# A change to a kernel

A Trainium2 kernel in Tile. Each change is traced through the code before it is run; then its result is given, and at the end why.

## The inputs

From the reference program:

~~~python
kernel_name = 'mk_macaron_d1_jaxref_r4_a65c74'
~~~

The reference program's inputs, by name, type and shape:

~~~text
L0_attn_x: float32 [8, 1024, 256]
L0_attn_gamma_h: float32 [256]
L0_attn_wq_h: float32 [256, 512]
L0_attn_wkv_h: float32 [256, 1024]
L0_attn_wo_h: float32 [512, 256]
L0_attn_ln_g: float32 [256]
L0_attn_ln_b: float32 [256]
L0_attn_wqkv_l: float32 [256, 1536]
L0_attn_wo_l: float32 [512, 256]
L0_attn_rt_q: float32 [256]
L0_attn_rt_kv: float32 [256]
L0_ffn_router_w: float32 [256, 8]
L0_ffn_router_b: float32 [8]
L0_ffn_W1: float32 [8, 256, 128]
L0_ffn_b1: float32 [8, 128]
L0_ffn_W2: float32 [8, 128, 256]
L0_ffn_b2: float32 [8, 256]
~~~

## The kernel

This version passes the check below. Parts that the changes do not touch are left out, as marked.

~~~python
import math
from bisect import insort
from contextlib import ExitStack
import concourse.bacc as bacc
import concourse.bass as bass
import concourse.tile as tile
from concourse import mybir
from concourse.bass import ts
from concourse.masks import make_identity
from concourse._compat import with_exitstack
from concourse.tensor_handle import Tile
F32 = mybir.dt.float32
BF16 = mybir.dt.bfloat16
F16 = mybir.dt.float16
I32 = mybir.dt.int32
AF = mybir.ActivationFunctionType
ALU = mybir.AluOpType
AX = mybir.AxisListType
PSUM = bass.MemoryType.PSUM
DRAM = bass.MemoryType.DRAM
# ... lines 21 to 23 left out
P = 128
B, N, D = 8, 1024, 256
NT = N // P
KD = D // P
E, FE = 8, 128
H, DH, W = 8, 64, 64
INNER = H * DH
KI = INNER // P
NSEL = 256
HALF = 512
# ... lines 34 to 45 stand in the diff
SIGNAL = {PE: 45, DVE: 26, ACT: 24, POOL: 24, DMA: 17}
SWITCH = 1295
AHEAD = 40
ROUNDS, MORE = 5, 1.15
RATE = 270.0
# ... lines 51 to 53 left out
def span(a):
    if not isinstance(a, bass.AP):
# ... lines 56 to 62 left out
    row = math.prod(t.shape[1:])
# ... lines 64 to 70 left out
class Op:
    def __init__(self, plan, engines, call, outs, ins, kind, **how):
        self.engines, self.call, self.kind, self.how = engines, call, kind, how
        self.outs, self.ins = outs, ins
        self.k, self.group, self.waits, self.made = len(plan.ops), None, (), None
        self.behind = None
        plan.ops.append(self)
    def cost(self, engine):
        kind, how = self.kind, self.how
        n = max(map(free, self.outs + [a for a in self.ins if a.shape[0] > 1]), default=1)
        psum = any(a.space == PSUM for a in self.ins)
        if kind == "numbers":
            return 700, 700
        if kind == "dma":
            return how["issue"], 0
        if engine == PE:
            return how["work"], 0
        if engine == ACT:
            if how.get("sums"):
                return 216 + n, 365 + n
            t = 71 + 0.84 * n + (0 if kind == "copy" else 100)
            return t, t + 100
        if engine == POOL:
            t = {"pow": 1610, "mult": 360 + 1.4 * n}.get(kind, 60 + 0.8 * n)
            return t, t + 45
        if kind == "bn_stats":
            return 330, 410
        if kind == "scalar_tensor_tensor" and not psum and not how.get("sums"):
            return 70 + 1.2 * n, 165 + 1.2 * n
        t = 70 + n * {"memset": 0.8, "copy": 1.04 if psum else 0.52}.get(kind, 1.04)
        if how.get("sums"):
            return t + 70, t + 145
        return t, t + 95
class Engine:
    def __init__(self, plan, name):
        self.plan, self.name = plan, name
    def __getattr__(self, method):
        def record(*args, **kw):
            issue = getattr(getattr(self.plan.nc, self.name), method)
            outs = [args[0]] if args else [kw["out"]]
            rest = list(args[1:]) + [v for k, v in kw.items() if k not in ("out", "accum_out")]
            how, kind = {}, method
            if kw.get("accum_out") is not None:
                outs.append(kw["accum_out"])
                how["sums"] = True
            rest += [a.ap for a in rest if isinstance(a, bass.IndirectOffsetOnAxis)]
            tensors = (bass.AP, Tile)
            outs = [a for a in outs if isinstance(a, tensors)]
            ins = [a for a in rest if isinstance(a, tensors)]
            engines = (self.name,)
            if "dma" in method:
                kind = "dma"
                here = [a for a in outs + ins[:1] if a.space != DRAM] or outs
                how["bytes"] = 4 * math.prod(here[0].shape)
# ... lines 125 to 132 stand in the diff
                op = kw.get("op")
                kind = {ALU.pow: "pow", ALU.mult: "mult"}.get(op, method)
            elif self.name == ACT and method == "activation":
                how["func"] = args[2]
            elif method in ("tensor_copy", "copy"):
                kind = "copy"
            op = Op(self.plan, engines, lambda _: issue(*args, **kw), outs, ins, kind, **how)
# ... lines 140 to 142 left out
    def work(method, out, ins, kw):
# ... lines 144 to 146 left out
        if ins[0].dtype in (BF16, F16):
# ... lines 148 to 153 left out
class Plan:
# ... lines 155 to 162 left out
    def pool(self, ctx, name, bufs, **where):
        made = ctx.enter_context(self.tc.tile_pool(name=name, bufs=1, **where))
# ... lines 165 to 167 left out
            def tile(shape, dtype, tag, name):
                if shared:
                    count[tag] = count.get(tag, -1) + 1
                    tag = f"{tag}.{count[tag] % bufs}"
                t = made.tile(shape, dtype, tag=tag, name=name)
                if shared:
                    self.tag[t.name] = tag
                return t
        return Pool
    def banked(self, ctx, name, bufs, **where):
        made = ctx.enter_context(self.tc.tile_pool(name=name, bufs=1, **where))
# ... lines 179 to 185 left out
        class Pool:
            @staticmethod
            def tile(shape, dtype, name):
                i = len(self.loose)
                self.loose.append((shape, dtype, name))
                if self.draft:
                    assert self.draft.loose[i] == self.loose[i]
                    return ready[i]
                t = make(shape, dtype, name, 0)
                self.tag[t.name] = i
                return t
        return Pool
    def copy(self, dst, src):
        nc = self.nc
# ... lines 200 to 205 stand in the diff
            return getattr(nc, engine).tensor_tensor(dst, dst, by, op=ALU.mult)
        return Op(self, (DVE, POOL), call, [dst], [dst, by], "mult")
    def count(self, dst, src):
        nc = self.nc
        def call(_):
            with nc.allow_low_precision(reason="whole numbers up to 8"):
                return nc.vector.tensor_reduce(dst, src, axis=AX.X, op=ALU.add)
        return Op(self, (DVE,), call, [dst], [src], "tensor_reduce")
    def numbers(self, index):
        nc, values = self.nc, []
        def call(_):
            made, got = nc.values_load_multi_w_load_instructions(
                index,
                engines=[SP],
                min_val=0,
                max_val=E - 1,
                skip_runtime_bounds_check_because="the experts' numbers are bounded on the chip",
            )
            values.extend(got)
            return made[0]
        o = Op(self, (DMA,), call, [], [index], "numbers")
        return o, values
    def fetch(self, dst, table, numbers, i):
        nc = self.nc
        read, values = numbers
        def call(_):
            return nc.sync.dma_start(
                out=dst,
                in_=table[bass.ds(values[i], 1), :, :].rearrange("e p c -> (e p) c"),
            )
        o = Op(
# ... lines 237 to 243 left out
            issue=550,
            lag=1600,
# ... lines 246 to 248 left out
    def edges(self):
        ops = self.ops
        seen, tiles = {}, {}
        before = [set() for _ in ops]
        for o in ops:
            mine = set()
# ... lines 255 to 270 left out
            before[o.k].update(q.k for q in o.waits)
# ... lines 272 to 305 left out
        after = [[] for _ in before]
# ... lines 307 to 310 left out
    def in_turn(self, before, result, bank_of):
        place = {k: i for i, (_, k, _) in enumerate(result)}
        before = [set(qs) for qs in before]
# ... lines 314 to 321 left out
    def schedule(self, before, after, rank):
# ... lines 323 to 331 left out
        table, array, lane, end = None, (128, 128), 0.0, 0.0
# ... lines 333 to 349 left out
        def next_of(e):
            best, looked = None, 0
            for r, k in waiting[e]:
                how = ops[k].how
# ... lines 354 to 427 left out
    def backward(self, before, result, length, bank_of):
        n = len(self.ops)
        before = self.in_turn(before, result, bank_of)
        after = self.turned(before)
        begin, engine = [0.0] * n, [None] * n
# ... lines 433 to 438 left out
        for k in range(n):
            if not missing[k]:
                insort(waiting[engine[k]], (-begin[k], -k))
# ... lines 442 to 451 left out
        for _ in range(n):
# ... lines 453 to 470 left out
    def order(self):
        before = self.edges()
        after = self.turned(before)
        this = best = self.schedule(before, after, range(len(self.ops)))
        for _ in range(ROUNDS):
            from_end = self.backward(before, *this[1:])
            this = self.schedule(before, after, [-t for t in from_end])
            best = min(best, this, key=lambda x: x[0])
        self.best = best
        self.opened = list(best[3].items())
        return [(k, e) for _, k, e in best[1]]
    def emit(self, order):
        tc = self.tc
        with tc.manual_schedule():
            for k, e in order:
# ... lines 486 to 488 left out
                for q in o.waits:
                    tc.add_manual_dep(o.made, q.made.name, SYNC, reason="what was sent is there")
# ... lines 491 to 498 left out
        order = draft.order()
# ... lines 500 to 522 left out
    order=None,
):
    cons = nc.pool(ctx, "cons", 1)
    one = nc.pool(ctx, "one", 1)
    two = nc.pool(ctx, "two", 2)
    three = nc.pool(ctx, "three", 3)
# ... lines 529 to 533 left out
    passing = nc.pool(ctx, "passing", 4, space=DRAM)
    h_a = [dram.tile([N, D], F32, tag=f"h_a{b}", name=f"h_a{b}") for b in range(B)]
    h_b = [dram.tile([N, D], F32, tag=f"h_b{b}", name=f"h_b{b}") for b in range(B)]
    wpk = dram.tile([E, P, WROW], F32, tag="wpk", name="wpk")
    def by_tile(src, b):
        return src[b].rearrange("(t p) d -> p t d", p=P)
# ... lines 540 to 543 left out
    x1_0 = one.tile([P, NT, D], F32, tag="x1", name="x1_0at")
# ... lines 545 to 585 left out
    nc.gpsimd.affine_select(
# ... lines 587 to 590 left out
        base=0,
        pattern=[[1, E], [-1, E]],
        channel_multiplier=0,
    )
    later = cons.tile([P, P], BF16, tag="later", name="later")
    nc.gpsimd.memset(later, 1.0)
    nc.gpsimd.affine_select(
# ... lines 598 to 601 left out
        base=0,
        pattern=[[1, P]],
        channel_multiplier=-1,
    )
    ones = cons.tile([P, 1], F32, tag="ones", name="ones")
    nc.gpsimd.memset(ones, 1.0)
    ones_b = cons.tile([P, P], BF16, tag="ones_b", name="ones_b")
    nc.gpsimd.memset(ones_b, 1.0)
    first = cons.tile([P, slots(MOST)], F32, tag="first", name="first")
    nc.gpsimd.iota(
        first,
        pattern=[[P, slots(MOST)]],
        base=0,
# ... lines 615 to 621 stand in the diff
        base=0,
        channel_multiplier=0,
        allow_small_or_imprecise_dtypes=True,
# ... lines 625 to 633 stand in the diff
            t,
            pattern=[[tiles, NT]],
            base=base,
# ... lines 637 to 643 stand in the diff
    for i in range(3):
        nc.sync.dma_start(out=b2_sb[32 * i : 32 * i + E, :], in_=b2).behind = first_loads[4]
        nc.gpsimd.iota(
            expert[32 * i : 32 * i + 32, :],
            pattern=[[0, 1]],
            base=0,
            channel_multiplier=1,
            allow_small_or_imprecise_dtypes=True,
        )
    all_sel = cons.tile([96, E], BF16, tag="all_sel", name="all_sel")
    nc.vector.tensor_scalar(all_sel, place_f[:96, :E], expert, None, op0=ALU.is_equal)
# ... lines 655 to 659 left out
        nc.vector.tensor_tensor(b2_sb, b2_sb, b2_part, op=ALU.subtract)
# ... lines 661 to 674 left out
    gam16 = cons.tile([P, KD], F32, tag="gam16", name="gam16")
    nc.vector.tensor_scalar_mul(gam16, gam_sb, D**0.5)
    evict = nc.copy
# ... lines 678 to 699 left out
    qT = one.tile([P, KI, N], F32, tag="qT", name="qT")
    light_done, written = [0], {}
    last_tiles, ended = [], [0]
    def sized(pool, shape, dtype, tag, name, most):
        t = pool.tile([shape[0], most], dtype, tag=tag, name=name)
        t = t[:, : math.prod(shape[1:])]
        return t if len(shape) == 2 else t.rearrange("p (a b) -> p a b", a=shape[1])
    def split(at, n):
        shape = list(at.shape)
        low = sized(one, shape, F32, "low", f"low_{n}", 2 * MOST * NT)
        high = sized(one, shape, F32, "high", f"high_{n}", 2 * MOST * NT)
        whole = sized(two, shape, I32, "cmp", f"whole_{n}", 512)
# ... lines 712 to 714 left out
        nc.vector.tensor_tensor(low, at, high, op=ALU.subtract)
        return high, low
    def who(dst, high, low, tiles, numbers, starts, stops, n):
        tiled = sized(two, [P, NT, tiles], F16, "cmp2", f"tiled_{n}", NT * slots(MOST))
        nc.vector.tensor_tensor(
            tiled,
            high.unsqueeze(2).to_broadcast([P, NT, tiles]),
            first[:, :tiles].unsqueeze(1).to_broadcast([P, NT, tiles]),
            op=ALU.is_equal,
        )
        nc.vector.tensor_tensor(
            tiled, tiled, numbers.unsqueeze(2).to_broadcast([P, NT, tiles]), op=ALU.mult
        )
        spot = two.tile([P, NT, P], F16, tag="cmp", name=f"spot_{n}")
        for t in range(NT):
            nc.vector.tensor_scalar(
                spot[:, t, :], place, low[:, t : t + 1], None, op0=ALU.is_equal
            )
        for t in range(NT):
            nc.tensor.matmul(
                dst,
                spot[:, t, :],
                tiled[:, t, :],
# ... lines 738 to 747 stand in the diff
        lg = small([P, T, E], "lg")
        rank = small([P, T, E], "erank")
        for i_b, b in enumerate(group):
            n = f"{b}f{f}"
            y = one.tile([P, NT, D], F32, tag="rows", name=f"rows_{n}")
            asked = nc.sync.dma_start(out=y, in_=by_tile(src, b))
            asked.waits = completed[b] if f else ()
            asked.behind = first_loads[9] if group == FIRST[0] and not f else None
            mv, rstd = yield from stats(y, n)
            ls = lg[:, ts(i_b, NT), :]
            for hf in range(2):
                yT = one.tile([P, KD, HALF], F32, tag="yTf", name=f"yTf_{n}_{hf}")
                for h in range(2):
                    pt = bank(f"pt_{n}_{hf}_{h}")
                    for i in range(2):
                        t = 4 * hf + 2 * h + i
                        normalise(y[:, t, :], y[:, t, :], mv, rstd, t)
                        for k in range(KD):
# ... lines 766 to 772 stand in the diff
                yield
            better(ls, rank[:, ts(i_b, NT), :], NT, n)
            yield
        chosen = sized(two, [P, T, E], BF16, "cmp", f"chosen_{g}", 1024)
        nc.vector.tensor_scalar(chosen, rank, 2.0, None, op0=ALU.is_lt)
        pc = bank(f"pc_{g}")
        flat = chosen.rearrange("p t e -> p (t e)")
        nc.tensor.matmul(pc[:, : E * T], later, flat, start=True, stop=True)
        nc.tensor.matmul(pc[:, E * T : 2 * E * T], ones_b, flat, start=True, stop=True)
        cnt = sized(two, [P, E, T], F32, "cmp", f"cnt_{g}", 512)
        nc.vector.tensor_copy(cnt, pc[:, E * T : 2 * E * T].rearrange("p (t e) -> p e t", e=E))
# ... lines 784 to 793 left out
        nc.vector.tensor_reduce(tot, cnt, axis=AX.X, op=ALU.add)
# ... lines 795 to 804 left out
        nc.vector.tensor_tensor(off, off, upto[:, :, T - 1], op=ALU.subtract)
        nc.vector.tensor_tensor(upto, upto, cnt, op=ALU.subtract)
        nc.vector.tensor_tensor(
            upto, upto, off.unsqueeze(2).to_broadcast([P, E, T]), op=ALU.add
        )
        slot = small([P, T, E], "slot")
        nc.vector.tensor_tensor(
            slot,
            pc[:, : E * T].rearrange("p (t e) -> p t e", e=E),
            upto.rearrange("p e t -> p t e"),
            op=ALU.add,
# ... lines 816 to 822 stand in the diff
            nc.vector.tensor_scalar(mine, rank, float(c), None, op0=ALU.is_equal)
            nc.vector.tensor_tensor(took, mine, slot, op=ALU.mult)
            nc.vector.tensor_reduce(at_f[:, c, :], took, axis=AX.X, op=ALU.add)
            nc.vector.tensor_tensor(took, mine, lg, op=ALU.mult)
# ... lines 827 to 839 stand in the diff
        places = [(i_b, c) for i_b in range(many) for c in range(2)]
        for i_b, c in places:
            who(
                pw[:, :NS],
# ... lines 844 to 856 stand in the diff
            cmp,
            end.unsqueeze(1).to_broadcast([P, NS, E]),
            first[:, :NS].unsqueeze(2).to_broadcast([P, NS, E]),
            op=ALU.is_le,
        )
        te = sized(two, [P, NS], F32, "cmp2", f"te_{g}", NT * slots(MOST) // 2)
        nc.vector.tensor_reduce(te, cmp, axis=AX.X, op=ALU.add)
        nc.vector.tensor_scalar_min(te, te, float(E - 1))
        te_i = sized(two, [1, NS], I32, f"te_i_{f}", f"te_i_{g}", slots(MOST))
        nc.vector.tensor_copy(te_i, te[0:1, :])
# ... lines 867 to 889 stand in the diff
                        None,
                        rows_of,
                        bass.IndirectOffsetOnAxis(
                            ap=token[:, q + j + i : q + j + i + 1], axis=0
                        ),
                        bounds_check=many * N - 1,
                    )
                    w = wpool.tile([P, WROW], F32, tag="wt", name=f"wt_{m}_{i}")
                    nc.fetch(w, wpk, numbers, j + i)
                    wt.append(w)
                pt = bank(f"pt_{m}")
# ... lines 901 to 906 stand in the diff
                )
                for i in range(two_of):
                    for k in range(KD):
                        nc.tensor.matmul(
                            ph[:, j + i, :],
                            wt[j + i][:, ts(k, FE)],
# ... lines 913 to 915 left out
                        )
            act = two.tile([P, 4, P], F32, tag="act", name=f"act_{n}_{q}")
            for i in range(here):
                nc.scalar.activation(act[:, i, :], ph[:, i, :], AF.Gelu, bias=wt[i][:, WROW - 1 : WROW])
# ... lines 920 to 926 stand in the diff
                    nc.tensor.matmul(
                        po[:, ts(i, D)],
                        sel[:, s : s + 1].to_broadcast([96, P]),
                        b2_s,
# ... lines 931 to 933 left out
                    nc.tensor.matmul(
                        po[:, ts(i, D)],
                        act[:, j + i, :],
                        wt[j + i][:, KD * FE : KD * FE + D],
                        start=False,
# ... lines 939 to 952 stand in the diff
        gt = two.tile([P, tiles, E, E], F32, tag="cmp", name=f"gt_{n}")
        eq = two.tile([P, tiles, E, E], F32, tag="cmp", name=f"eq_{n}")
        nc.vector.tensor_tensor(gt, other, mine, op=ALU.is_gt)
        nc.vector.tensor_tensor(eq, other, mine, op=ALU.is_equal)
        nc.vector.tensor_tensor(
            eq, eq, lower.unsqueeze(1).to_broadcast([P, tiles, E, E]), op=ALU.mult
        )
        nc.vector.tensor_tensor(gt, gt, eq, op=ALU.add)
        nc.vector.tensor_reduce(rank, gt, axis=AX.X, op=ALU.add)
    def logits(dst, yT, tiles, n):
# ... lines 963 to 978 left out
    def softmax(best, name_of):
        e = name_of("gexp")
        nc.vector.tensor_tensor(e, best[1], best[0], op=ALU.subtract)
        ex = name_of("gex")
        nc.gpsimd.tensor_tensor(ex, econst.to_broadcast([P, e.shape[1]]), e, op=ALU.pow)
        gate = name_of("gate0"), name_of("gate1")
        nc.vector.tensor_scalar(e, ex, 1.0, 2.0, op0=ALU.add, op1=ALU.mult)
        nc.vector.reciprocal(gate[0], e)
        nc.vector.tensor_tensor(gate[1], gate[0], ex, op=ALU.mult)
        return gate
    def dense(rows_of, weights, n, yT=None):
# ... lines 990 to 1015 left out
        mine, best = [], []
        both = two.tile([P, 3, m, E], F32, tag="cmp", name=f"mine_{n}")
# ... lines 1018 to 1023 left out
        gate = softmax(best, lambda tag: sized(one, [P, m], F32, tag, f"{tag}_{n}", MOST * NT))
# ... lines 1025 to 1031 left out
        for e in range(E):
            ph = pexp.tile([P, 4, P], F32, tag="ph", name=f"ph_{n}_{e}")
            flat = ph.rearrange("p i c -> p (i c)")[:, : m * P]
# ... lines 1035 to 1046 left out
            for j in range(0, m, 2):
                po = bank(f"po_{n}_{e}_{j}")
# ... lines 1049 to 1063 left out
                for i in range(2):
                    nc.vector.scalar_tensor_tensor(
                        rows_of[j + i],
                        po[:, ts(i, D)],
                        weight[:, j + i, e : e + 1],
                        rows_of[j + i],
                        op0=ALU.mult,
# ... lines 1071 to 1097 stand in the diff
        nc.vector.tensor_reduce(
            nmax.rearrange("p (c j) -> p c j", c=2),
            sim.rearrange("p j c k -> p c j k"),
            axis=AX.X,
            op=ALU.max,
# ... lines 1103 to 1106 left out
        asum = three.tile([P, 4], F32, tag="asum", name=f"asum_{n}")
        for c in range(2):
            for j in range(2):
                i = 2 * c + j
                nc.scalar.activation(
# ... lines 1112 to 1114 left out
                    bias=nmax[:, i : i + 1],
# ... lines 1116 to 1125 left out
        at = three.tile([P, 4, P], F32, tag="at", name=f"at_{n}")
# ... lines 1127 to 1193 left out
    def values_light(a, vside, t, g, loT, n):
        at = keys_first(a, OWN, f"{n}_{g}_0")
# ... lines 1196 to 1213 left out
        for c in range(2):
            for w in beside:
                for j in range(2):
# ... lines 1217 to 1221 left out
                    else:
                        vs = v[r, t + 2 * w - 1, hh : hh + DH]
                    nc.tensor.matmul(
                        pav[r, q : q + W],
                        vs,
                        bt[r, c, w * W : (w + 1) * W],
                        start=False,
                        stop=(c == 1 and w == beside[-1]),
                    )
# ... lines 1231 to 1245 stand in the diff
        for t in range(NT):
            normalise(x1[:, t, :], x1[:, t, :], mv, rstd, t)
            if t % 4 == 3:
                yield
        rstd2 = two.tile([P, NT], F32, tag="rstd2", name=f"rstd2_{n}")
        nc.vector.tensor_tensor(rstd2, rstd, rstd, op=ALU.mult)
        nc.vector.tensor_tensor(rstd2, rstd2, mv[:, :, 1], op=ALU.mult)
        nc.vector.tensor_scalar_add(rstd2, rstd2, EPS)
        nc.gpsimd.tensor_tensor(rstd2, rstd2, mhalf, op=ALU.pow)
        assert not xTs
        xT = one.tile([P, KD, N], F32, tag="xT", name=f"xT_{n}")
        for hf in range(2):
            for h in (2 * hf, 2 * hf + 1):
                pt = bank(f"pt_{n}_{h}")
                for i in range(2):
                    t = 2 * h + i
                    y = two.tile([P, D], F32, tag="y", name=f"y_{n}_{t}")
                    nc.vector.tensor_scalar_mul(y, x1[:, t, :], rstd2[:, t : t + 1])
# ... lines 1264 to 1276 stand in the diff
        sc = two.tile([P, 2, NT], F32, tag="sc", name=f"sc_{n}")
        for t in range(NT):
            for r in range(2):
                junk = two.tile([P, D], F32, tag="y", name=f"junk_{n}_{t}_{r}")
                nc.vector.scalar_tensor_tensor(
                    junk,
                    x1[:, t, :],
                    1.0,
                    rt_sb[:, r, :],
                    op0=ALU.mult,
# ... lines 1287 to 1316 left out
        for i in range(8):
            if i == 4:
                nc.vector.tensor_tensor(left, left, behind, op=ALU.add)
            over = two.tile([P, 1024], BF16, tag="cmp", name=f"over_{n}_{i}")[:, : 30 * NT]
# ... lines 1321 to 1327 left out
            many = one.tile([P, 30], BF16, tag="many", name=f"many_{n}_{i}")
# ... lines 1329 to 1353 left out
        flat = taken.rearrange("p r i t -> p (r i t)")
        nc.tensor.matmul(pc_of(pr, 0), later, flat, start=True, stop=True)
        nc.tensor.matmul(pc_of(pr, 1), ones_b, flat, start=True, stop=True)
# ... lines 1357 to 1381 left out
        nc.vector.scalar_tensor_tensor(
            place_of, place_of, -2.0 * NSEL, flat, op0=ALU.add, op1=ALU.mult
# ... lines 1384 to 1386 left out
        nc.vector.scalar_tensor_tensor(
            rank, place_of[:, :, 0], 2.0 * NSEL, place_of[:, :, 1], op0=ALU.add, op1=ALU.add
        )
        high, low = split(rank, n)
# ... lines 1391 to 1397 stand in the diff
    def heavy(b, chosen, spread):
        n = f"{b}at"
        token = chosen[b]
        hbuf = one.tile([P, 4096], F32, tag="hbuf", name=f"hbuf_{n}")
        zT = hbuf[:, :1024].rearrange("p (r k c) -> p r k c", r=2, k=KD)
        hqT = hbuf[:, 1024:2048].rearrange("p (c q) -> p c q", c=KI)
        hkT = hbuf[:, 2048:3072].rearrange("p (c q) -> p c q", c=KI)
        hv = hbuf[:, 3072:4096].rearrange("p (c i) -> p c i", c=2)
        best = []
        for r in range(2):
            rows_r = hbuf[:, 3072 + 2 * D * r : 3072 + 2 * D * (r + 1)]
            rows_r = rows_r.rearrange("p (c d) -> p c d", c=2)
            for c in range(2):
                nc.gpsimd.indirect_dma_start(
# ... lines 1412 to 1415 left out
                    bounds_check=N - 1,
# ... lines 1417 to 1429 left out
        for r in range(2):
            rows_r = best[r]
            for c in range(2):
                normalise(rows_r[:, c, :], rows_r[:, c, :], mv[:, 2 * r : 2 * r + 2, :], rn[:, 2 * r : 2 * r + 2], c)
            pz = bank(f"pz_{n}_{r}")
            for k in range(KD):
                for c in range(2):
                    nc.tensor.transpose(
# ... lines 1438 to 1446 stand in the diff
            for k in range(KD):
                nc.tensor.matmul(
                    pq[:, :NSEL],
                    wq_sb[:, k, ts(c, P)],
                    zT[:, 0, k, :],
# ... lines 1452 to 1458 stand in the diff
                    pk[:, :NSEL],
                    wkv_sb[:, k, ts(c, P)],
                    zT[:, 1, k, :],
# ... lines 1462 to 1468 stand in the diff
            for k in range(KD):
                nc.tensor.matmul(
                    pv,
                    zT[:, 1, k, ts(jc, P)],
# ... lines 1473 to 1476 left out
            evict(hv[:, jc, :], pv)
        yield
        results = []
# ... lines 1480 to 1503 left out
    def project(b, xTs, hf):
# ... lines 1505 to 1519 left out
        for c in range(KI):
            pk = bank(f"lk_{n}_{c}_{hf}")
# ... lines 1522 to 1529 left out
            evict(kT[:, c, ts(hf, HALF)], pk)
            yield
            pq = bank(f"lq_{n}_{c}_{hf}")
            for k in range(KD):
                nc.tensor.matmul(
                    pq,
                    wqkv_sb[:, k, ts(c, P)],
                    xT[:, k, ts(hf, HALF)],
# ... lines 1538 to 1544 stand in the diff
                    del xTs[b]
            yield
    def light(b):
        n = f"{b}at"
        has, sides = {}, {}
        last_rows_of = []
        if b == B - 1:
            t = one.tile([P, NT, D], F32, tag="x1", name="x1_last")
# ... lines 1553 to 1555 left out
        def prepare(t):
            ha = three.tile([P, D], F32, tag="ha", name=f"ha_{n}_{t}")
            nc.sync.dma_start(out=ha, in_=by_tile(h_a, b)[:, t, :]).waits = completed.get(b, ())
# ... lines 1559 to 1568 left out
        def finish(t, loT):
            po = bank(f"lo_{n}_{t}")
# ... lines 1571 to 1587 left out
        for t in range(NT):
            loT = two.tile([P, KI, P], F32, tag="loT", name=f"loT_{n}_l{t}")
            for g in range(2):
                assert written[0] == b and (t < 3 or written[1] == b)
                a = scores_light(t, g, f"{n}l{t}")
                if waiting is not None:
# ... lines 1594 to 1607 left out
    def add_heavy(b, h):
        n = f"{b}at"
        sent = []
        for qt in range(2):
            o = nc.gpsimd.indirect_dma_start(
# ... lines 1613 to 1616 left out
                bounds_check=N - 1,
                compute_op=ALU.add,
# ... lines 1619 to 1621 left out
        completed[b] = sent
    def first_dense():
        tiles = [x1_0[:, t, :] for t in range(NT)]
        for hf in range(2):
            yT = qT[:, :KD, ts(hf, HALF)]
            yield from dense(tiles[4 * hf : 4 * hf + 4], experts_0, f"0f0_{hf}", yT)
    def last_dense(c, last_weights):
# ... lines 1629 to 1631 left out
        yield from dense(last_tiles[2 * c : 2 * c + 2], last_weights, f"7f1_{c}")
        for t in (2 * c, 2 * c + 1):
            nc.sync.dma_start(out=by_tile(out, B - 1)[:, t, :], in_=last_tiles[t])
        yield
    routed, results = ({}, {}), ({}, {})
    xTs, chosen, spread, completed = {}, {}, {}, {}
    def first_rows(group):
        return rows(0, x, group, routed[0])
    def first_experts(group):
# ... lines 1641 to 1647 stand in the diff
    def project_of(b, hf):
        if b < B:
            yield from project(b, xTs, hf)
    def last_rows(group):
        return rows(1, h_b, group, routed[1])
    def last_experts(group):
# ... lines 1654 to 1660 stand in the diff
        yield
    def steps(group):
        return 5 * len(group) + 4, -(-slots(len(group)) // 4)
    sides = []
    for group in FIRST:
        a, z = steps(group)
        at = group[0] - 2
        if group == FIRST[0]:
            sides.append((first_rows(group), a, -2.15, -1.7))
            sides.append((first_experts(group), z, -1.3, -0.3))
# ... lines 1671 to 1674 left out
    for group in LAST:
# ... lines 1676 to 1683 left out
        at = b - 0.28 if b in EARLY else b
# ... lines 1685 to 1692 left out
        at = B - 1 + (4 * c + 5) / 17
# ... lines 1694 to 1698 left out
    for _, _, stage in sorted(order_of, key=lambda o: o[:2]):
        next(stage, None)
    assert all(next(stage, None) is None for stage, _, _, _ in sides)
    if order:
        nc.emit(order)
def kernel(**inputs):
# ... lines 1705 to 1712 left out
    at = {k[len("L0_attn_") :]: v for k, v in inputs.items() if k.startswith("L0_attn_")}
# ... lines 1714 to 1734 left out
    for name, a in given.items():
        a = np.ascontiguousarray(a)
        arrays[f"in_{name}"] = a
        args.append(
            nc.dram_tensor(f"in_{name}", a.shape, mybir.dt.from_np(a.dtype), kind="ExternalInput").ap()
        )
    args.append(nc.dram_tensor("out_x", (B, N, D), F32, kind="ExternalOutput").ap())
# ... lines 1742 to 1745 left out
~~~

## The check

Each version is built for the chip and then run in the instruction-level simulator with its race detector on. The run must end, and the outputs must be finite and agree with the reference within bounds. A version can fail by a data race, a semaphore race, a deadlock, NaN or inf, wrong values, a read of memory that it has not written, or a refusal by the build. The simulator fills memory that was never written with NaN and refuses most reads of bytes that still belong to an earlier tile. Tile gives a tile its slot at its first write; tiles of one tag take their slots in the order in which the code first writes them, while other ready work may be reordered; a deadlock over slots is found when the kernel is built. The race detector takes semaphore waits and drains, with what follows from them, as order. Queue order serves between TensorE's matmuls and transposes, except in the row-tile case below; on another engine it does not order a compute instruction's write after an earlier compute instruction's read, whatever the distance. It also counts as data races, when nothing orders them, two engines on one PSUM bank and 32-partition quadrant, reads included; two matmuls from different row tiles of one tiling mode into one bank and quadrant; and two Pool instructions in which different Q7 cores both read or both write the same 16 partitions, the cores being counted from each operand's start partition. A wait on an engine's compute instruction covers its earlier compute instructions. Most reads of SBUF or PSUM bytes last written under another tensor's name are refused, padding included.

## Change 1, to the kernel above

~~~diff
--- before.py
+++ after.py
@@ -34,12 +34,13 @@
 EPS = 1e-5
 MASKED = -(2.0**100)
 FIRST = ((1,), (2, 3), (4, 5), (6, 7))
-LAST = ((0, 1), (2, 3), (4, 5), (6,))
+LAST = ((0, 1), (2, 3), (4,), (5,), (6,))
 EARLY = (7,)
 MOST = max(map(len, FIRST + LAST))
 def slots(many):
     return (many * 2 * N + E * (P - 1)) // P
 WROW = KD * FE + D + 1
+YROW = D + 2
 PE, DVE, ACT, POOL, DMA = "tensor", "vector", "scalar", "gpsimd", "sync"
 ENGINES = (PE, DVE, ACT, POOL, DMA)
 LATE, LATE_DMA = 150, 500
@@ -125,8 +126,9 @@
                 how["issue"] = 660 if here[0].shape[-1] <= DH else 440
                 how["lag"] = 1450
                 if self.name == POOL:
-                    how["issue"] = 1890 if kw.get("compute_op") else 1300
-                    how["lag"] = 4400 if kw.get("compute_op") else 2700
+                    adds = kw.get("compute_op") or kw.get("accum_op")
+                    how["issue"] = 1890 if adds else 1300
+                    how["lag"] = 4400 if adds else 2700
             elif self.name == PE:
                 how.update(self.work(method, outs[0], ins, kw))
             elif self.name == POOL:
@@ -200,6 +202,18 @@
         def call(engine):
             return nc.vector.tensor_copy(dst, src) if engine == DVE else nc.scalar.copy(dst, src)
         return Op(self, (DVE, ACT), call, [dst], [src], "copy")
+    def affine(self, dst, src, by, plus=None):
+        nc = self.nc
+        def call(engine):
+            if engine == DVE and plus is not None:
+                return nc.vector.tensor_scalar(dst, src, by, plus, op0=ALU.mult, op1=ALU.add)
+            if engine == DVE:
+                return nc.vector.tensor_scalar_mul(dst, src, by)
+            if plus is not None:
+                return nc.scalar.activation(dst, src, AF.Identity, bias=plus, scale=by)
+            return nc.scalar.mul(dst, src, by)
+        ins = [a for a in (src, by, plus) if isinstance(a, (bass.AP, Tile))]
+        return Op(self, (DVE, ACT), call, [dst], ins, "affine")
     def scale(self, dst, by):
         nc = self.nc
         def call(engine):
@@ -615,7 +629,7 @@
         channel_multiplier=0,
         allow_small_or_imprecise_dtypes=True,
     )
-    place_f = two.tile([P, D], F32, tag="o", name="place_f")[:, :P]
+    place_f = two.tile([P, D], F32, tag="yp", name="place_f")[:, :P]
     nc.gpsimd.iota(
         place_f,
         pattern=[[1, P]],
@@ -625,9 +639,9 @@
     )
     place = cons.tile([P, P], F16, tag="place", name="place")
     nc.vector.tensor_copy(place, place_f)
-    by_row = cons.tile([P, NT], F32, tag="by_row", name="by_row")
+    by_row = cons.tile([P, MOST * NT], F32, tag="by_row", name="by_row")
     by_part = cons.tile([P, MOST * NT], F32, tag="by_part", name="by_part")
-    for t, tiles, parts, base in [(by_row, P, 1, 0)] + [
+    for t, tiles, parts, base in [(by_row[:, ts(i, NT)], P, 1, i * N) for i in range(MOST)] + [
         (by_part[:, ts(i, NT)], 1, NT, i * N) for i in range(MOST)
     ]:
         nc.gpsimd.iota(
@@ -637,7 +651,21 @@
             channel_multiplier=parts,
             allow_small_or_imprecise_dtypes=True,
         )
-    b2_sb = two.tile([P, D], F32, tag="o", name="b2_sb")[:96, :]
+    signed = []
+    for f, t in enumerate((by_part, by_row)):
+        both = cons.tile([P, 2, MOST * NT], F32, tag=f"signed{f}", name=f"signed{f}")
+        nc.vector.tensor_scalar_add(both[:, 0], t, 1.0)
+        nc.vector.tensor_scalar_mul(both[:, 1], both[:, 0], -1.0)
+        signed.append(both)
+    dummy = cons.tile([P, 1], F32, tag="dummy", name="dummy")
+    nc.gpsimd.iota(
+        dummy,
+        pattern=[[0, 1]],
+        base=0,
+        channel_multiplier=1,
+        allow_small_or_imprecise_dtypes=True,
+    )
+    b2_sb = two.tile([P, D], F32, tag="yp", name="b2_sb")[:96, :]
     nc.vector.memset(b2_sb, 0.0)
     expert = cons.tile([96, 1], F32, tag="expert", name="expert")
     nc.gpsimd.memset(expert, -1.0)
@@ -738,10 +766,13 @@
                 start=(starts and t == 0),
                 stop=(stops and t == NT - 1),
             )
+    def placed(t, i, f):
+        t = t[ts(i, N), :]
+        return t.rearrange("(t p) d -> p t d" if f else "(p t) d -> p t d", t=NT)
     def rows(f, src, group, routed):
         many, g = len(group), f"{group[0]}f{f}"
         NS, T = slots(many), many * NT
-        ys = passing.tile([MOST * N, D], F32, tag=f"y{f}", name=f"y_{g}")[: many * N, :]
+        ys = passing.tile([MOST * N, YROW], F32, tag=f"y{f}", name=f"y_{g}")[: many * N, :]
         def small(shape, name, dtype=F32, pool=one):
             most = math.prod(shape[1:]) * MOST // many if T in shape else shape[1]
             return sized(pool, shape, dtype, name, f"{name}_{g}", most)
@@ -766,7 +797,7 @@
                             nc.tensor.transpose(pt[:, ts(2 * k + i, P)], y[:, t, ts(k, P)], ident)
                     evict(yT[:, :, ts(h, 2 * P)], pt.rearrange("p (k c) -> p k c", k=KD))
                 nc.sync.dma_start(
-                    out=ys[ts(i_b, N), :].rearrange("(p t) d -> p t d", t=NT)[:, ts(hf, 4), :],
+                    out=placed(ys, i_b, f)[:, ts(hf, 4), :D],
                     in_=y[:, ts(hf, 4), :],
                 )
                 logits(ls[:, ts(hf, 4), :], yT, 4, f"{n}_{hf}")
@@ -816,7 +847,7 @@
         )
         yield
         at_f = small([P, 2, T], "at_f")
-        at, best = small([P, 2, T], f"at_{f}", I32, (two, three)[f]), []
+        best = []
         for c in range(2):
             both = two.tile([P, 2, T, E], F32, tag="cmp", name=f"mine_{g}_{c}")
             mine, took = both[:, 0], both[:, 1]
@@ -827,13 +858,16 @@
             l = small([P, T], f"best{c}")
             nc.vector.tensor_reduce(l, took, axis=AX.X, op=ALU.add)
             best.append(l)
-        nc.vector.tensor_copy(at, at_f)
+        both = small([P, T, 2], "gates")
         gate = softmax(
             best,
-            lambda tag: small(
-                [P, T], *((f"{tag}_{f}", F32, (two, three)[f]) if tag[:4] == "gate" else (tag,))
-            ),
-        )
+            lambda tag: both[:, :, int(tag[4])] if tag[:4] == "gate" else small([P, T], tag),
+        )
+        for i_b in range(many):
+            nc.sync.dma_start(
+                out=placed(ys, i_b, f)[:, :, D:],
+                in_=both[:, ts(i_b, NT), :],
+            )
         high, low = split(at_f, g)
         yield
         pw = bank(f"pw_{g}")
@@ -844,13 +878,36 @@
                 high[:, c, ts(i_b, NT)],
                 low[:, c, ts(i_b, NT)],
                 NS,
-                by_part[:, ts(i_b, NT)],
+                signed[f][:, c, ts(i_b, NT)],
                 (i_b, c) == places[0],
                 (i_b, c) == places[-1],
                 f"{g}_{i_b}_{c}",
             )
         token = sized(two, [P, NS], I32, f"token_{f}", f"token_{g}", slots(MOST))
-        nc.vector.tensor_copy(token, pw[:, :NS])
+        goal = sized(two, [P, NS], I32, f"goal_{f}", f"goal_{g}", slots(MOST))
+        pick = sized(two, [P, 2, NS], F32, f"pick_{f}", f"pick_{g}", 2 * slots(MOST))
+        whose = sized(two, [P, NS], F32, "cmp2", f"whose_{g}", NT * slots(MOST) // 2)
+        row = sized(two, [P, NS], F32, "cmp2", f"row_{g}", NT * slots(MOST) // 2)
+        nc.vector.tensor_copy(row, pw[:, :NS])
+        for i, op in enumerate((ALU.is_ge, ALU.is_lt)):
+            nc.vector.tensor_scalar(pick[:, i], row, 0.0, None, op0=op)
+        nc.vector.scalar_tensor_tensor(whose, row, -1.0, row, op0=ALU.mult, op1=ALU.max)
+        nc.vector.tensor_scalar_add(whose, whose, -1.0)
+        nc.vector.tensor_scalar(row, whose, 0.0, None, op0=ALU.max)
+        nc.vector.tensor_copy(token, row)
+        nc.vector.scalar_tensor_tensor(
+            row, pick[:, 1], float(many * N), whose, op0=ALU.mult, op1=ALU.add
+        )
+        nc.vector.tensor_scalar(
+            whose, whose, 0.0, float(2 * many * N + 1), op0=ALU.is_lt, op1=ALU.mult
+        )
+        nc.vector.tensor_tensor(row, row, whose, op=ALU.add)
+        nc.vector.tensor_scalar(whose, whose, 0.0, None, op0=ALU.is_gt)
+        spare = sized(two, [P, NS], F32, "cmp", f"spare_{g}", 512)
+        nc.vector.tensor_scalar(spare, first[:, :NS], dummy, None, op0=ALU.add)
+        nc.vector.tensor_tensor(spare, spare, whose, op=ALU.mult)
+        nc.vector.tensor_tensor(row, row, spare, op=ALU.add)
+        nc.vector.tensor_copy(goal, row)
         yield
         cmp = two.tile([P, NS, E], F32, tag="cmp", name=f"ends_{g}")
         nc.vector.tensor_tensor(
@@ -867,23 +924,23 @@
         sel = sized(two, [96, NS], BF16, f"sel_{f}", f"sel_{g}", slots(MOST))
         nc.vector.tensor_scalar(sel, te[:96, :], expert, None, op0=ALU.is_equal)
         for i_b, b in enumerate(group):
-            here = ts(i_b, NT)
-            routed[b] = (at[:, :, here], [a[:, here] for a in gate], te_i, sel, ys, token)
+            routed[b] = (goal, pick, te_i, sel, ys, token)
         yield
     def experts(f, group, routed, results):
         many, n = len(group), f"{group[0]}f{f}"
         NS = slots(many)
-        _, _, te_i, sel, rows_of, token = routed[group[0]]
-        ys = passing.tile([slots(MOST) * P, D], F32, tag=f"ys{f}", name=f"ys_{n}")[: NS * P, :]
+        goal, pick, te_i, sel, rows_of, token = routed[group[0]]
+        size = 2 * many * N + NS * P
+        ys = passing.tile([2 * MOST * N + slots(MOST) * P, D], F32, tag=f"ys{f}", name=f"ys_{n}")[:size, :]
         for q in range(0, NS, 4):
             here = min(4, NS - q)
-            wt = []
+            wt, gate = [], []
             numbers = nc.numbers(te_i[0:1, q : q + here])
             ph = pexp.tile([P, 4, P], F32, tag="ph", name=f"ph_{n}_{q}")
             for j in range(0, here, 2):
                 m = f"{n}_{q}_{j}"
                 two_of = min(2, here - j)
-                xp = three.tile([P, 2, D], F32, tag="xp", name=f"xp_{m}")
+                xp = three.tile([P, 2, YROW], F32, tag="xp", name=f"xp_{m}")
                 for i in range(two_of):
                     nc.gpsimd.indirect_dma_start(
                         xp[:, i, :],
@@ -901,6 +958,17 @@
                 for i in range(two_of):
                     for k in range(KD):
                         nc.tensor.transpose(pt[:, ts(2 * i + k, P)], xp[:, i, ts(k, P)], ident)
+                mine = three.tile([P, 2, 2], F32, tag="mine", name=f"mine_{m}")[:, :two_of]
+                nc.vector.tensor_tensor(
+                    mine,
+                    xp[:, :two_of, D:],
+                    pick[:, :, q + j : q + j + two_of].rearrange("p c s -> p s c"),
+                    op=ALU.mult,
+                )
+                gate.append(three.tile([P, 2], F32, tag="gate", name=f"gate_{m}"))
+                nc.vector.tensor_tensor(
+                    gate[-1][:, :two_of], mine[:, :, 0], mine[:, :, 1], op=ALU.add
+                )
                 xT = two.tile([P, 2, KD, P], F32, tag="xTe", name=f"xTe_{m}")
                 evict(
                     xT[:, :two_of].rearrange("p i k c -> p (i k c)"), pt[:, : two_of * D]
@@ -920,7 +988,6 @@
             for j in range(0, here, 2):
                 m = f"{n}_{q}_{j}"
                 two_of = min(2, here - j)
-                r0 = (q + j) * P
                 po = bank(f"po_{m}")
                 for i in range(two_of):
                     s = q + j + i
@@ -939,14 +1006,20 @@
                         stop=True,
                     )
                 yp = two.tile([P, 2, D], F32, tag="yp", name=f"yp_{m}")
-                evict(yp[:, :two_of].rearrange("p i d -> p (i d)"), po[:, : two_of * D])
-                nc.sync.dma_start(
-                    out=ys[r0 : r0 + two_of * P, :].rearrange("(i p) d -> p i d", p=P),
-                    in_=yp[:, :two_of, :],
-                )
+                for i in range(two_of):
+                    s = q + j + i
+                    nc.affine(yp[:, i, :], po[:, ts(i, D)], gate[j // 2][:, i : i + 1])
+                    o = nc.gpsimd.indirect_dma_start(
+                        ys,
+                        bass.IndirectOffsetOnAxis(ap=goal[:, s : s + 1], axis=0),
+                        yp[:, i, :],
+                        None,
+                        bounds_check=size - 1,
+                    )
+                    o.group = f"sent_{n}"
             yield
-        for b in group:
-            results[b] = (ys, NS * P)
+        for i, b in enumerate(group):
+            results[b] = [ys[ts(c * many + i, N), :] for c in range(2)]
     def better(ls, rank, tiles, n):
         mine = ls.unsqueeze(3).to_broadcast([P, tiles, E, E])
         other = ls.unsqueeze(2).to_broadcast([P, tiles, E, E])
@@ -1071,27 +1144,19 @@
                         op1=ALU.add,
                     )
             yield
-    def combine(dst, routed, results, t, n):
-        (at, gate), (ys, size) = routed[:2], results
-        for c in range(2):
-            col = slice(t, t + 1)
-            got = three.tile([P, D], F32, tag="got", name=f"got{c}_{n}_{t}")
-            nc.gpsimd.indirect_dma_start(
-                got,
-                None,
-                ys,
-                bass.IndirectOffsetOnAxis(ap=at[:, c, col], axis=0),
-                bounds_check=size - 1,
-            )
-            nc.vector.scalar_tensor_tensor(
-                dst, got, gate[c][:, col], dst, op0=ALU.mult, op1=ALU.add
-            )
-    def last(b, routed, results):
-        for t in range(NT):
-            o = two.tile([P, D], F32, tag="o", name=f"o_{b}_{t}")
-            nc.sync.dma_start(out=o, in_=by_tile(h_b, b)[:, t, :]).waits = completed[b]
-            combine(o, routed[b], results[b], t, f"{b}o")
-            nc.sync.dma_start(out=by_tile(out, b)[:, t, :], in_=o)
+    def adding(dst, table):
+        return nc.gpsimd.dma_start(out=dst, in_=table, accum_op=ALU.add, max_dma_last_dim=4 * HALF)
+    def last(b, results):
+        whole = lambda t: t.rearrange("(p t) d -> p (t d)", p=P)
+        o = nc.sync.dma_start(out=whole(out[b]), in_=whole(h_b[b]))
+        o.waits = completed[b]
+        yield
+        for table in results[b]:
+            before = o
+            o = adding(whole(out[b]), whole(table))
+            o.waits = (before,)
+            yield
+        for _ in range(NT - 3):
             yield
     def soften(sim, keys, n):
         nmax = three.tile([P, 4], F32, tag="nmax", name=f"nmax_{n}")
@@ -1231,15 +1296,16 @@
         evict(loT[:, ts(g, 2), :].rearrange("p c q -> p (c q)"), pav[:, : 2 * P])
     def pc_of(pr, i):
         return pr[:, ts(i, 4 * NT)]
-    def front(b, routed, results, xTs, chosen):
+    def front(b, results, xTs, chosen):
         n = f"{b}at"
         x1 = x1_0
         if b:
             x1 = one.tile([P, NT, D], F32, tag="x1", name=f"x1_{n}")
             nc.sync.dma_start(out=x1, in_=by_tile(x, b))
         for t in range(NT):
-            if b:
-                combine(x1[:, t, :], routed[b], results[b], t, n)
+            if b and t < 2:
+                flat = lambda a: a.rearrange("p t d -> p (t d)")
+                adding(flat(x1), flat(results[b][t].rearrange("(p t) d -> p t d", t=NT)))
             yield
         nc.sync.dma_start(out=by_tile(h_a, b), in_=x1)
         mv, rstd = yield from stats(x1, f"{n}a")
@@ -1264,13 +1330,11 @@
                     for k in range(KD):
                         nc.tensor.transpose(pt[:, ts(2 * k + i, P)], y[:, ts(k, P)], ident)
                 for k in range(KD):
-                    nc.vector.tensor_scalar(
+                    nc.affine(
                         xT[:, k, ts(h, 2 * P)],
                         pt[:, ts(k, 2 * P)],
                         lng_sb[:, k : k + 1],
                         lnb_sb[:, k : k + 1],
-                        op0=ALU.mult,
-                        op1=ALU.add,
                     )
             yield
         xTs[b] = xT
@@ -1391,7 +1455,7 @@
         token = two.tile([P, 2, 2], I32, tag="best", name=f"best_i_{n}")
         for r in range(2):
             pw = bank(f"pw_{n}_{r}")
-            who(pw[:, :2], high[:, r, :], low[:, r, :], 2, by_row, True, True, f"{n}_{r}")
+            who(pw[:, :2], high[:, r, :], low[:, r, :], 2, by_row[:, :NT], True, True, f"{n}_{r}")
             nc.vector.tensor_copy(token[:, r, :], pw[:, :2])
             yield
         chosen[b] = token
@@ -1438,9 +1502,7 @@
                         pz[:, ts(2 * k + c, P)], rows_r[:, c, ts(k, P)], ident
                     )
             for k in range(KD):
-                nc.vector.tensor_scalar_mul(
-                    zT[:, r, k, :], pz[:, ts(k, NSEL)], gam16[:, k : k + 1]
-                )
+                nc.affine(zT[:, r, k, :], pz[:, ts(k, NSEL)], gam16[:, k : k + 1])
         yield
         for c in range(KI):
             pq = bank(f"pq_{n}_{c}")
@@ -1452,7 +1514,7 @@
                     start=(k == 0),
                     stop=(k == KD - 1),
                 )
-            nc.scalar.mul(hqT[:, c, :], pq[:, :NSEL], DH**-0.5)
+            nc.affine(hqT[:, c, :], pq[:, :NSEL], DH**-0.5)
             pk = bank(f"pk_{n}_{c}")
             for k in range(KD):
                 nc.tensor.matmul(
@@ -1462,7 +1524,7 @@
                     start=(k == 0),
                     stop=(k == KD - 1),
                 )
-            nc.vector.tensor_copy(hkT[:, c, :], pk[:, :NSEL])
+            evict(hkT[:, c, :], pk[:, :NSEL])
         yield
         for jc in range(2):
             pv = bank(f"pv_{n}_{jc}")
@@ -1538,7 +1600,7 @@
                     start=(k == 0),
                     stop=(k == KD - 1),
                 )
-            nc.scalar.mul(qT[:, c, ts(hf, HALF)], pq, DH**-0.5)
+            nc.affine(qT[:, c, ts(hf, HALF)], pq, DH**-0.5)
             if c == KI - 1:
                 written[hf] = b
                 if hf == 1:
@@ -1641,7 +1703,7 @@
         yield from experts(0, group, routed[0], results[0])
     def front_of(b):
         if b < B:
-            yield from front(b, routed[0], results[0], xTs, chosen)
+            yield from front(b, results[0], xTs, chosen)
     def heavy_of(b):
         if b < B:
             yield from heavy(b, chosen, spread)
@@ -1654,7 +1716,7 @@
         yield from experts(1, group, routed[1], results[1])
     def last_sum(b):
         if b >= 0:
-            yield from last(b, routed[1], results[1])
+            yield from last(b, results[1])
     def attention_loads():
         for t, src in attention_weights:
             in_line(t, src)
~~~

### Trace

1. Hunks in order.
   - `LAST` splits (4, 5) into (4,), (5,). `YROW = 258` is new. The DMA cost also looks at `accum_op`.
   - `affine` is added, on DVE or ACT. `place_f` and `b2_sb` move from tag `o` to `yp`.
   - `by_row` widens to `MOST * NT`. `signed` and `dummy` are new constants.
   - `placed` is new. The `y{f}` DRAM table gets 258 columns. `at` goes away, and `gates` is stored and sent by DMA.
   - `who` gets signed numbers. `goal`, `pick`, `whose`, `row` and `spare` are new, and `routed` changes form.
   - `experts` gathers 258 columns, forms `mine` and `gate`, scales `po` into `yp`, and scatters to `ys`.
   - `combine` goes. `adding` and a new `last` come in. `front` adds with two DMAs. `xT`, `zT`, `hqT`, `hkT` and `qT` may take either engine.

2. `MOST`, `slots`. `MOST` stays 2. `slots(2)` = (4096+1016)//128 = 39 and `slots(1)` = 3064//128 = 23. One-batch groups already exist in both lists, so T = 8 shapes are not new. `small([P, T, 2], "gates")` has most = 16·2·2//2 = 32, or 8·2·2//1 = 32: one size.

3. Numbering. For f = 0, `placed` puts tile element (p, t) at row 8p+t, and `by_part` has step 1 and multiplier NT = 8, giving 8p+t. For f = 1, `placed` gives 128t+p, and `by_row` has step P and multiplier 1, giving 128t+p. Bases i·1024 match `ts(i, N)`. `signed = (by_part, by_row)` is indexed by f in the same order. Closed.

4. Does the F16 `tiled` hold the signed numbers? The largest is 2047+1 = 2048, and fp16 is exact for whole numbers up to 2048. `spot` is 0 or 1 and the sum is fp32 in PSUM. A slot belongs to one (token, choice), so the sum over all `places` has one nonzero term. Closed.

5. Decoding, for many = 2.
   - Row +1 (token 0, choice 0): pick = (1, 0), whose = 0, token 0, goal 0.
   - Row -2048: pick = (0, 1), `max(2048, -2048)` = 2048, whose = 2047, token 2047, goal 2048+2047 = 4095.
   - Row 0 (an empty slot): pick = (1, 0), whose = -1, token max(-1, 0) = 0. `row` = -1, plus 4097 = 4096, plus `first[s] + p` = 128s+p.
   - The last one is 4096+38·128+127 = 9087, and `size - 1` = 4096+4992-1 = 9087. In bounds, and no two scatters name one row.
   - The in-place forms go element by element at equal addresses. `dummy` is an fp32 [P, 1] scalar, written by the iota.

6. Rotating tags. `whose` and `row` take the two `cmp2` slots and `row` is written first. Each slot is its own tag `cmp2.k` in a pool of `bufs=1`, so the order between the two does not matter. `te` takes the next `cmp2` slot, `whose`'s, after its last read in the `spare` multiply. `spare` is 2048 bytes on `cmp`, whose tiles already reach that size. No cycle.

7. Are all 258 columns of a gathered row written? `[:, ts(hf, 4), :D]` for hf = 0 and 1 covers 0..255 of all eight t. `placed(...)[:, :, D:]` gets `both[:, ts(i_b, NT), :]`, shape [P, 8, 2], for each batch. `softmax` writes `both[:, :, 0]` by the reciprocal and `both[:, :, 1]` by the multiply, through `int(tag[4])`. "gexp" and "gex" fail the test `tag[:4] == "gate"` and go to `small`. The lambda is called after `both` is rebound. The gather index is at most many·N-1. Closed.

8. Gates in `experts`. `xp[:, :two_of, D:]` is [P, two_of, 2], and `pick` rearranged to "p s c" matches. For choice 1, pick (0, 1) selects column 257 = gate 1. For the last q of 39 slots, here = 3, so j = 2 has two_of = 1 and reads `[:, :1]` only. Two `gate` tiles per q out of three slots: the fourth reuses the first, whose readers are in the previous q. An empty slot gives a finite row times a finite gate, into a spare row. Nothing reads it.

9. `affine` operands. On DVE: PSUM in, SBUF out, [P, 1] scalars or a constant. On ACT: Identity with pointer scale and bias, or `mul`. ACTIVATE takes pointer scale and bias (the Trainium skill, ScalarE: Activation LUTs), and identity is filler in every table set, so no function is missing. Whether `nc.scalar.mul` takes a [P, 1] operand as multiplier is a point of the builder; the engine's scale allows it.

10. Can the two `affine` reads of one `po` bank be on DVE and ACT at once? The two columns blocks of `po` share a bank and all four quadrants, and so do the pairs in `pt` and `pz`. Such reads do collide (the Trainium skill, PSUM). For these reads `emit` sets only an order; Tile still derives the waits, and it serialises any same-bank pair of two engines within a tensor. `po`, `pt` and `pz` are each one tensor, so the second reader waits. Within one total emission order, such a wait cannot form a cycle. Closed, on Tile's tracking.

11. Scatters into `ys`. All are on Pool, with `o.group = f"sent_{n}"`. The handling of groups in `edges` and `emit` is left out. The rows are disjoint by step 5, so running them together does no harm to values. The open question is whether the readers (`adding`) wait for every scatter. `add_heavy` keeps a `sent` list and its readers take `waits`; here the readers of `results[b]` have no such list. `ys` is a pool tile that Tile follows, and the reading DMA touches it after all the writes. No printed line removes that dependency, so the question stays a risk and is not a finding.

12. Are all rows that get read written? Each table is `ys[ts(c * many + i, N)]`, that is c·many·N + i·N + local. Every token has one slot for choice 0 and one for choice 1, so all 2·many·N rows are written under this tile's name. With five groups in `LAST`, group (6,) reuses the tag of (0, 1).

13. `front`. `x1` is loaded as (t p), so [p, t] is token 128t+p; the table read "(p t)" gives row 8p+t, the same token by step 3. The flat runs are 2048 elements and `max_dma_last_dim` = 2048. Accumulate belongs to GpSimd's DMA, which is the engine used. The load, the first add and the second add all write the tile `x1`, so they are serialised. The store to `h_a` reads `x1` later.

14. `last`. The f = 1 rows are in natural order, as are `h_b[b]` and `out[b]`; `whole` views all three as 128 × 2048. The copy waits on `completed[b]`. Each add carries `o.waits = (before,)`, so the read-modify-writes of `out[b]` do not overlap. The yields are 1+2+5 = 8, as the old loop had. `front` still yields 8 times in its loop.

15. The rest. `place_f` and `b2_sb` take `yp.0` and `yp.1` ahead of any expert tile, at half its size. `by_row[:, :NT]` has base 0 and is right for `heavy`. Removed are 2·1024 bytes of `o`, 3·1024 of `got`, and `at`. Added are about 624 (`goal`), 1248 (`pick`), 256 (`signed`) and under 300 of small tiles: no net growth.

16. Weighing. Indices, bounds, coverage and exactness all close by hand. The riskiest new access is the read of `results[b]` after grouped scatters; it rests on Tile's tracking of the tile `ys`, and on the unique `goal` rows from the `spare` lines. Next is the pair of bank reads on two engines, which Tile serialises. No failure follows from the printed lines, so the forecast is a pass, with the left-out group handling as the main doubt.

Verdict before the run: it passes the check (chance of passing: 75 in 100).

### Result

The version passed the check.

## Why change 1 passed

A near version failed with a data race:

~~~text
RaceCondition: Single-core race (core 0)
WRITE(ys_1f0_1706) without proper synchronization with prior op WRITE(ys_1f0_1706) that updates DMASW4_49 to 32, but this WRITE only waited on DMASW4_49 >= 16. Both are SDMA packets (numbered per (queue, engine) ring, over the whole run, in the order their producers registered them): prior is packet #12 on SWDGE queue 0 (qPoolDynamic) engine 0; current is packet #19 on SWDGE queue 0 (qPoolDynamic) engine 0: same ring (engine 0), but no packet from #12 up to (not including) #19 carries DMB or WB, and a bit on the later packet itself orders nothing before it. Remedy: DMB or WB on the earlier pac [cut]
[cut]
~~~

From that version to this one:

~~~diff
--- before.py
+++ after.py
@@ -904,7 +904,8 @@
         nc.vector.tensor_tensor(row, row, whose, op=ALU.add)
         nc.vector.tensor_scalar(whose, whose, 0.0, None, op0=ALU.is_gt)
-        nc.vector.scalar_tensor_tensor(
-            row, whose, dummy, row, op0=ALU.mult, op1=ALU.add
-        )
+        spare = sized(two, [P, NS], F32, "cmp", f"spare_{g}", 512)
+        nc.vector.tensor_scalar(spare, first[:, :NS], dummy, None, op0=ALU.add)
+        nc.vector.tensor_tensor(spare, spare, whose, op=ALU.mult)
+        nc.vector.tensor_tensor(row, row, spare, op=ALU.add)
         nc.vector.tensor_copy(goal, row)
         yield
@@ -930,6 +931,6 @@
         NS = slots(many)
         goal, pick, te_i, sel, rows_of, token = routed[group[0]]
-        size = 2 * many * N + P
-        ys = passing.tile([2 * MOST * N + P, D], F32, tag=f"ys{f}", name=f"ys_{n}")[:size, :]
+        size = 2 * many * N + NS * P
+        ys = passing.tile([2 * MOST * N + slots(MOST) * P, D], F32, tag=f"ys{f}", name=f"ys_{n}")[:size, :]
         for q in range(0, NS, 4):
             here = min(4, NS - q)
~~~

The risk lies in the scatters into `ys`. They share `o.group = f"sent_{n}"`; how a group relaxes ordering is in left-out lines, but the near run shows two writes of one `ys` not fully ordered. They are safe only if no two name the same row. Real rows are unique: one slot per token and choice.

Empty slots decode to `row` = -1 and get `2 * many * N + 1` added, giving 2·many·N. The near version then added only `dummy`, the partition number p. In group (1,), many = 1, so every slot s with an empty partition p wrote row 2048+p. Two scatters that both had p empty met there. The message fits: WRITE against WRITE on `ys_1f0_1706`, waiting for `DMASW4_49` >= 16 where the prior write brings it to 32. The message names packets, not slots; but the two versions differ only in the rows that empty slots get and in the room for them, so the pair is two scatters with an empty slot on one partition.

This version adds `first[:, :NS]` plus `dummy`, that is 128s+p, and `size = 2 * many * N + NS * P` gives room: 2048+2944 = 4992 rows, highest 2048+22·128+127 = 4991. The deciding rule, that same-row writes of two scatters race when the later one is not ordered after the earlier one's full completion, comes from the message; the Trainium skill (DMA) likewise says DMAs on one engine or queue are not ordered. `results[b]` never reads the spare rows, so the near collision would leave outputs unchanged (not run on a chip).

The trace in hindsight. The forecast was right. Step 5 decided it: it took the empty slot to 4096+128s+p, found the last row 9087 equal to `size - 1`, and concluded that no two scatters name one row. Step 11 used that for the grouped writes, and step 16 named the `spare` lines. The result settles, for the simulator only, step 11's doubt whether the readers of `results[b]` wait for every scatter, step 9's doubt about `nc.scalar.mul` with a [P, 1] operand as far as the schedule chose that path, and step 10's trust in the same-bank waits. Steps 10 and 11 rested on Tile's tracking and on left-out group handling.

To carry over. When a gather is turned into grouped scatters that are not ordered among themselves, work out the destination row of every padding slot as well as of the real ones, across all scatters, and check that the table has a row for each.
